# A change to a kernel

A Trainium2 kernel in raw Bass. Each change is traced through the code before it is run; then its result is given, and at the end why.

## The inputs

From the reference program:

~~~python
kernel_name = 'mk_conv_attn_hybrid_d2_conv_nchw512_r4_e4db18'
~~~

The reference program's inputs, by name, type and shape:

~~~text
x: float32 [16, 128, 32, 32]
L0_conv_gamma: float32 [1]
L0_conv_beta: float32 [1]
L1_attn_Wq: float32 [128, 128]
L1_attn_Wk: float32 [128, 128]
L1_attn_Wv: float32 [128, 128]
L1_attn_Wo: float32 [128, 128]
L1_attn_bo: float32 [128]
L1_ffn_gate_w: float32 [4, 128]
L1_ffn_thr_w: float32 [1, 128]
L1_ffn_fc1_w: float32 [4, 128, 128]
L1_ffn_lora_A: float32 [4, 128, 16]
L1_ffn_lora_B: float32 [4, 16, 128]
L1_ffn_fc2_w: float32 [4, 128, 128]
~~~

## The kernel

This version passes the check below. Parts that the changes do not touch are left out, as marked.

~~~python
import math
from contextlib import ExitStack
import concourse.bass as bass
from concourse import mybir
F32 = mybir.dt.float32
BF16 = mybir.dt.bfloat16
ALU = mybir.AluOpType
ACT = mybir.ActivationFunctionType
AX = mybir.AxisListType
P = 128
B = 16
# ... lines 12 to 17 stand in the diff
EPS_LOG = 1e-8
GROUP = 4
EPS_GN = 1e-5
TINY = 1e-30
TINY_LOG = 1e-18
SQUARINGS = 7
TAYLOR = [1.0 / math.factorial(n) for n in range(7)]
QUADS = B // 4
class Memory:
    pass
class Count:
    def __init__(self, sem, base=0):
        self.sem, self.base, self.n = sem, base, 0
    def up(self, ins, by=1):
        self.n += by
        ins.then_inc(self.sem, by)
        return self.value()
    def value(self):
        return self.base + self.n
def chained(eng, count, ins):
    hold(eng, count.sem, count.up(ins))
def hold(eng, sem, value):
    eng.wait_ge(sem, value)
    eng.sem_inc(Passed.sem, 1)
class Passed:
    sem = None
def refine_root(nc, eng, sem, at, root, of, spare):
    nc.vector.reciprocal(spare, root).then_inc(sem, 1)
    eng.wait_ge(sem, at + 1)
    nc.vector.tensor_tensor(spare, spare, of, ALU.mult).then_inc(sem, 1)
# ... lines 48 to 52 left out
def constants(nc, mem):
    with ExitStack() as ctx:
        filled = ctx.enter_context(nc.semaphore("filled"))
        block = ctx.enter_context(nc.Block())
        @block.gpsimd
        def _(pool):
            nc.gpsimd.memset(mem.ident[:], 0.0).then_inc(filled, 1)
# ... lines 60 to 67 left out
            nc.gpsimd.affine_select(out=mem.ident[:], in_=mem.ident[:], compare_op=ALU.not_equal, fill=1.0,
# ... lines 69 to 80 left out
def column_norms(nc, mem, sems, base):
    squares_ready, squares_used, norms_summed = sems
    def act_part(act, source_ready, ready_at, norms_ready):
        for c in range(4):
# ... lines 85 to 87 left out
            nc.scalar.activation(mem.product[c % 2][:, :].rearrange("p (m n) -> p m n", m=4),
                                 mem.even[:, 4 * c:4 * c + 4, :], ACT.Square).then_inc(squares_ready, 1)
# ... lines 90 to 92 left out
    def collect(act, c, norms_ready):
        act.wait_ge(norms_summed, base * 4 + c + 1)
        nc.scalar.activation(mem.weights[:, c // 2, 0, 4 * (c % 2):4 * (c % 2) + 4, :],
                             mem.dots[c % 2][:, 0:4 * S].rearrange("p (m j) -> p m j", m=4),
                             ACT.Copy).then_inc(norms_ready, 1)
    def pe_part(pe, norms_ready, ready_base):
        for c in range(4):
# ... lines 100 to 102 left out
            sq = mem.product[c % 2][:, :].rearrange("p (mj r) -> p mj r", r=S)
            for r in range(S):
                last = nc.tensor.matmul(mem.dots[c % 2][:, 0:4 * S], mem.ident[:], sq[:, :, r],
# ... lines 106 to 108 left out
def normalise(nc, mem, x_dram):
    with ExitStack() as ctx:
        def sem(name):
            return ctx.enter_context(nc.semaphore(name))
        loaded, step, act_done, pe_done = sem("x_loaded"), sem("prep_step"), sem("prep_act"), sem("prep_pe")
# ... lines 114 to 116 left out
        sums = ctx.enter_context(nc.sbuf_tensor("sums", [P, 4, B], F32))
        ps = mem.dots[0]
        block = ctx.enter_context(nc.Block())
        tr = "p m (c r) -> p m r c"
        @block.sync
        def _(sp):
            sp.dma_start(mem.odd[:], x_dram).then_inc(loaded, 16)
# ... lines 124 to 132 left out
        def _(act):
            act.wait_ge(step, 2)
            scratch = mem.work[:].rearrange("p s (m n) -> p (s m) n", n=N)
            for m in range(B):
                if m >= 12:
                    act.wait_ge(squared, m - 11)
                nc.scalar.activation(scratch[:, m % 12, :], mem.even[:, m, :], ACT.Square,
# ... lines 140 to 147 left out
        def _(dve):
            dve.wait_ge(loaded, 16)
            nc.vector.tensor_reduce(sums[:, 0, :], mem.odd[:], AX.X, ALU.add).then_inc(step, 1)
            dve.wait_ge(pe_done, 1)
            nc.vector.tensor_tensor(mem.even[:], mem.odd[:],
# ... lines 153 to 155 left out
            nc.vector.tensor_tensor(mem.odd[:].rearrange("p m (r c) -> p m r c", r=S),
                                    mem.even[:].rearrange("p m (r c) -> p m r c", r=S),
                                    mem.even[:].rearrange(tr, c=S), ALU.add).then_inc(step, 1)
# ... lines 159 to 166 left out
            nc.vector.tensor_tensor(mem.even[:], mem.odd[:],
# ... lines 168 to 170 left out
            for h in range(2):
                last = nc.vector.tensor_reduce(sums[:, 2, HB * h:HB * h + HB], mem.weights[:, h, 0], AX.X, ALU.add)
# ... lines 173 to 176 left out
            diag = mem.even[:, :, 0:N:S + 1]
            nc.vector.tensor_tensor(diag, diag, mem.shift[:].rearrange("p (m n) -> p m n", n=1).broadcast_to([P, B, S]),
                                    ALU.add).then_inc(step, 1)
def jacobi(nc, mem):
    with ExitStack() as ctx:
        def sem(name):
            return ctx.enter_context(nc.semaphore(name))
        def small(name, *shape):
            return ctx.enter_context(nc.sbuf_tensor(name, [P, 2] + list(shape), F32))
        twice_dot = small("twice_dot", HB, PAIRS)
        weighed = small("weighed", HB, 2, PAIRS)
        cross = small("cross", HB, PAIRS)
        gap = small("gap", HB, PAIRS)
        radicand = small("radicand", HB, PAIRS)
        root = small("root", HB, PAIRS)
        gap_abs = small("gap_abs", HB, PAIRS)
        gap_sign = small("gap_sign", 2, HB, PAIRS)
        inverse = small("inverse", HB, PAIRS)
        ratio = small("ratio", 2, HB, PAIRS)
        coef = small("coef", HB, 2, PAIRS)
        secant = small("secant", HB, PAIRS)
        cosine = small("cosine", HB, PAIRS)
        moved = small("moved", 2, HB, S)
        scale = small("scale", HB, S)
        prod_ready = [sem(f"prod_ready{h}") for h in range(2)]
        dots_done = [sem(f"dots_done{h}") for h in range(2)]
        dot_read = [sem(f"dot_read{h}") for h in range(2)]
        cross_ready = [sem(f"cross_ready{h}") for h in range(2)]
        gap_ready = [sem(f"gap_ready{h}") for h in range(2)]
        root_ready = [sem(f"root_ready{h}") for h in range(2)]
        sum_ready = [sem(f"sum_ready{h}") for h in range(2)]
        inverse_ready = [sem(f"inverse_ready{h}") for h in range(2)]
        act_step = sem("act_step")
        coef_ready = [sem(f"coef_ready{h}") for h in range(2)]
        sec_ready = [sem(f"sec_ready{h}") for h in range(2)]
# ... lines 212 to 217 stand in the diff
        scale_ready = sem("scale_ready")
        scaled = sem("scaled")
        norms_ready = sem("norms_ready")
        norm_sems = (sem("squares_ready"), None, sem("norms_summed"))
        dve_step, pool_step = sem("dve_step"), sem("pool_step")
        DVE_STEPS, POOL_STEPS, ACT_STEPS = 8, 22, 6
        def columns(buf, h):
            return buf[:, HB * h:HB * h + HB, :].rearrange("p m (j r) -> p m j r", r=S)
        def paired(buf, h):
            return buf[:, HB * h:HB * h + HB, :].rearrange("p m (s j r) -> p m s j r", s=2, r=S)
        def swapped(t):
            return t[:, :, ::-1]
        def over_sides(t):
            return t.rearrange("p m (s j) -> p m s j", s=1).broadcast_to([P, HB, 2, PAIRS])
        def twice(t):
            return t.rearrange("p m (s j) -> p s m j", s=1).broadcast_to([P, 2, HB, PAIRS])
        def places(src, dst):
            inner = dst[:, :, 2:S - 2]
# ... lines 236 to 256 stand in the diff
                        ins = nc.vector.tensor_tensor(to, a, b, ALU.add)
                        if n < 2:
                            step.up(ins)
# ... lines 260 to 266 stand in the diff
                    products(h, mem.even)
                with dve.Fori(0, ROUNDS // 2) as i:
                    round_(k0 + i * 2, mem.even, mem.odd)
                    round_(k0 + i * 2 + 1, mem.odd, mem.even)
# ... lines 271 to 276 stand in the diff
                                             lambda: nc.vector.tensor_tensor(w[:, h, 1], w[:, h, 1], moved[:, h, 0], ALU.mult))):
                        ins().then_inc(left_over, 1)
                        dve.wait_ge(left_over, sw * 6 + h * 3 + n + 1)
                    sb = scale[:, h].rearrange("p m (j r) -> p m j r", r=1).broadcast_to([P, HB, S, S])
                    nc.vector.tensor_tensor(columns(mem.even, h), columns(mem.odd, h), sb, ALU.mult).then_inc(scaled, 1)
                dve.wait_ge(scaled, sw * 2 + 2)
# ... lines 283 to 303 stand in the diff
                    nc.scalar.activation(gap_abs[:, h], gap[:, h], ACT.Abs)
                    nc.scalar.activation(gap_sign[:, h, 1], gap[:, h], ACT.Sign, bias=mem.tiny[:])
                    nc.scalar.activation(gap_sign[:, h, 0], gap[:, h], ACT.Sign, scale=-1.0, bias=mem.minus_tiny[:])
                    act.wait_ge(dots_done[h], k + 1)
                    nc.scalar.activation(twice_dot[:, h].rearrange("p m j -> p (m j)"), mem.dots[h][:, 0:P], ACT.Copy,
                                         scale=2.0).then_inc(dot_read[h], 1)
                    act.wait_ge(cross_ready[h], k + 1)
                    chained(act, step, nc.scalar.activation(root[:, h], radicand[:, h], ACT.Ln, bias=mem.tiny_log[:]))
                    nc.scalar.activation(root[:, h], root[:, h], ACT.Exp, scale=0.5).then_inc(root_ready[h], 1)
                    act.wait_ge(sum_ready[h], k + 1)
                    chained(act, step, nc.scalar.activation(inverse[:, h], root[:, h], ACT.Ln))
                    nc.scalar.activation(inverse[:, h], inverse[:, h], ACT.Exp, scale=-1.0).then_inc(inverse_ready[h], 1)
# ... lines 316 to 333 stand in the diff
                    act.wait_ge(scale_log, sw * 2 + h + 1)
                    nc.scalar.activation(scale[:, h], scale[:, h], ACT.Exp, scale=0.5).then_inc(scale_ready, 1)
                column_norms(nc, mem, norm_sems, sw)[0](act, scaled, (sw * 2 + 1, sw * 2 + 2), norms_ready)
        @block.gpsimd
        def _(pool):
            def round_(k):
                step = Count(pool_step, k * POOL_STEPS)
                for h in range(2):
                    w = mem.weights[:, h, 1].rearrange("p m (s j) -> p m s j", s=2)
                    norm = mem.weights[:, h, 0].rearrange("p m (s j) -> p m s j", s=2)
                    chained(pool, step, nc.gpsimd.tensor_tensor(gap[:, h], norm[:, :, 1], norm[:, :, 0], ALU.subtract))
                    nc.gpsimd.tensor_tensor(radicand[:, h], gap[:, h], gap[:, h], ALU.mult).then_inc(gap_ready[h], 1)
                    hold(pool, dot_read[h], k + 1)
                    chained(pool, step, nc.gpsimd.tensor_tensor(weighed[:, h], swapped(w), over_sides(twice_dot[:, h]),
                                                                ALU.mult))
                    chained(pool, step, nc.gpsimd.tensor_tensor(cross[:, h], weighed[:, h, :, 0], weighed[:, h, :, 1],
                                                                ALU.mult))
                    nc.gpsimd.tensor_tensor(radicand[:, h], radicand[:, h], cross[:, h], ALU.add).then_inc(cross_ready[h], 1)
                    hold(pool, root_ready[h], k + 1)
                    nc.gpsimd.tensor_tensor(root[:, h], root[:, h], gap_abs[:, h], ALU.add).then_inc(sum_ready[h], 1)
                    hold(pool, inverse_ready[h], k + 1)
                    chained(pool, step, nc.gpsimd.tensor_tensor(ratio[:, h], twice(inverse[:, h]), gap_sign[:, h], ALU.mult))
                    by_pair = ratio[:, h].rearrange("p s m j -> p m s j")
                    nc.gpsimd.tensor_tensor(coef[:, h], weighed[:, h], by_pair, ALU.mult).then_inc(coef_ready[h], 1)
                    hold(pool, coef_ready[h], k + 1)
                    chained(pool, step, nc.gpsimd.tensor_tensor(secant[:, h], coef[:, h, :, 0], coef[:, h, :, 1], ALU.mult))
                    nc.gpsimd.tensor_tensor(secant[:, h], mem.one[:], secant[:, h], ALU.subtract).then_inc(sec_ready[h], 1)
                    mv = moved[:, h].rearrange("p k m (s j) -> p k m s j", s=2)
                    chained(pool, step, nc.gpsimd.tensor_tensor(cross[:, h], cross[:, h], mem.half[:], ALU.mult))
                    chained(pool, step, nc.gpsimd.tensor_tensor(mv[:, 0], over_sides(cross[:, h]), by_pair, ALU.mult))
                    step.up(nc.gpsimd.tensor_tensor(mv[:, 0], mv[:, 0], norm, ALU.add))
                    hold(pool, cos_ready[h], k + 1)
                    chained(pool, step, nc.gpsimd.tensor_tensor(secant[:, h], secant[:, h], cosine[:, h], ALU.mult))
                    chained(pool, step, nc.gpsimd.tensor_tensor(secant[:, h], mem.two[:], secant[:, h], ALU.subtract))
                    chained(pool, step, nc.gpsimd.tensor_tensor(cosine[:, h], cosine[:, h], secant[:, h], ALU.mult))
                    nc.gpsimd.tensor_tensor(mv[:, 1], w, over_sides(cosine[:, h]), ALU.mult).then_inc(moved_ready[h], 1)
                    hold(pool, weights_ready[h], k + 1)
            for h in range(2):
                nc.gpsimd.memset(mem.weights[:, h, 1], 1.0).then_inc(ones_ready, 1)
            pool.wait_ge(ones_ready, 2)
            with pool.Fori(0, SWEEPS) as sw:
                with pool.Fori(0, ROUNDS) as i:
                    round_(sw * ROUNDS + i)
                hold(pool, left_over, sw * 6 + 6)
                hold(pool, norms_ready, sw * 4 + 4)
def logarithm(nc, mem):
    with ExitStack() as ctx:
        def sem(name):
            return ctx.enter_context(nc.semaphore(name))
        def per_column(name):
            return ctx.enter_context(nc.sbuf_tensor(name, [P, 2, HB, S], F32))
        true_square, true_length, hat_length = (per_column(n) for n in ("true_square", "true_length", "hat_length"))
        height, root_height, spare = (per_column(n) for n in ("height", "root_height", "log_spare"))
        factor = ctx.enter_context(nc.sbuf_tensor("factor", [P, B, S], F32))
        banks = mem.banks
        spectrum, step = sem("spectrum"), sem("log_step")
# ... lines 390 to 392 left out
        stage = mem.product[0].rearrange("p (r q j) -> p r q j", q=4, j=S)
        tcol = mem.work[:, 1].rearrange("p (k r) -> p k r", r=S)
        logs = mem.odd[:].rearrange("p (a b) n -> p a (b n)", a=QUADS)
        hat_square, left_over = mem.weights[:, :, 0], mem.weights[:, :, 1]
        fac2 = factor[:].rearrange("p (h m) c -> p h m c", h=2)
        block = ctx.enter_context(nc.Block())
        @block.scalar
        def _(act):
# ... lines 401 to 407 left out
            with act.Fori(0, QUADS) as g:
                for b in range(8):
                    act.wait_ge(turned, g * 8 + b + 1)
                    nc.scalar.activation(tcol[:, :, 4 * b:4 * b + 4],
                                         banks[b % 4][:].rearrange("p (r k) -> p k r", r=4), ACT.Copy).then_inc(turned_out, 1)
                for b in range(0, 8, 2):
                    act.wait_ge(formed, g * 8 + b + 1)
                    nc.scalar.activation(logs[:, g, 512 * b:512 * b + 512], banks[4 + b % 4][:], ACT.Copy)\
                        .then_inc(formed_out[0], 1)
        @block.vector
        def _(dve):
# ... lines 419 to 422 left out
            sh = mem.shift[:].rearrange("p (h m n) -> p h m n", h=2, n=1).broadcast_to([P, 2, HB, S])
# ... lines 424 to 433 left out
            with dve.Fori(0, QUADS) as g:
                fb = factor[:, bass.ds(g * 4, 4), :].rearrange("p q (j r) -> p q j r", r=1).broadcast_to([P, 4, S, S])
                src = mem.even[:, bass.ds(g * 4, 4), :].rearrange("p q (j r) -> p q j r", r=S)
                nc.vector.tensor_tensor(stage.rearrange("p r q j -> p q j r"), src, fb, ALU.mult).then_inc(staged, 1)
# ... lines 438 to 442 left out
            nc.vector.tensor_reduce(factor[:, 0, :], mem.odd[:].rearrange("p a (b n) -> p n (a b)", n=S), AX.X,
                                    ALU.add).then_inc(summed, 1)
        @block.tensor
        def _(pe):
            with pe.Fori(0, QUADS) as g:
                hold(pe, staged, g + 1)
                for b in range(8):
                    if b >= 4:
                        hold(pe, turned_out, g * 8 + b - 3)
                    for r in range(4):
                        last = nc.tensor.matmul(banks[b % 4][:, P * r:P * r + P],
                                                stage[:, 4 * b + r].rearrange("p q j -> p (q j)"), mem.ident[:],
# ... lines 455 to 469 left out
def quad_products(nc, bank, left, right, first):
    for k in range(16):
        for q in range(4):
            rows = slice(S * q, S * q + S)
            last = nc.tensor.matmul(bank[rows, S * k:S * k + S], left[rows, first + k, :], right[rows, first + k, :],
                                    start=True, stop=True)
    return last
def exponential(nc, mem, gamma_dram, beta_dram):
    TM = 32
# ... lines 479 to 481 left out
    with ExitStack() as ctx:
        def sem(name):
            return ctx.enter_context(nc.semaphore(name))
        def tile(name):
            return ctx.enter_context(nc.sbuf_tensor(name, [P, TM, S], F32))
        a1, a2, a3, low, high = (tile(n) for n in ("a1", "a2", "a3", "low", "high"))
        power = [tile("power0"), tile("power1")]
        scal = ctx.enter_context(nc.sbuf_tensor("scal", [P, 4], F32))
        offset = ctx.enter_context(nc.sbuf_tensor("offset", [P, S], F32))
        eye = ctx.enter_context(nc.sbuf_tensor("eye", [P, 2, S], F32))
        loaded, step, eyes = sem("gb_loaded"), sem("exp_step"), sem("eyes")
# ... lines 493 to 495 left out
        banks = mem.banks
        logs = mem.odd[:].rearrange("p m n -> p (m n)")
        block = ctx.enter_context(nc.Block())
# ... lines 499 to 506 left out
        def _(pool):
            for n, v in enumerate((c[0], c[3])):
# ... lines 509 to 511 left out
            for k, v in enumerate((c[0], c[3])):
# ... lines 513 to 518 left out
        def _(dve):
# ... lines 520 to 529 left out
            with dve.Fori(0, TILES) as t:
# ... lines 531 to 535 left out
                chained(dve, k, nc.vector.scalar_tensor_tensor(high[:], a1[:], c[4], over(eye[:, 1]), ALU.mult, ALU.add))
                dve.wait_ge(copied, t * (2 * STEPS) + 2)
                nc.vector.scalar_tensor_tensor(low[:], a2[:], c[2], low[:], ALU.mult, ALU.add)
                chained(dve, k, nc.vector.scalar_tensor_tensor(high[:], a2[:], c[5], high[:], ALU.mult, ALU.add))
# ... lines 540 to 547 left out
        def _(act):
            with act.Fori(0, TILES) as t:
                for n in range(STEPS):
# ... lines 551 to 553 left out
                    for g in range(2):
                        act.wait_ge(product_done, t * (2 * STEPS) + 2 * n + g + 1)
                        src = banks[2 * (n % 4) + g][:]
# ... lines 557 to 560 left out
                        nc.scalar.activation(out, src, ACT.Copy).then_inc(copied, 1 if n != 1 or g == 0 else 1)
# ... lines 562 to 566 left out
        def _(pe):
            with pe.Fori(0, TILES) as t:
                for n in range(STEPS):
                    left, right = {0: (a1, a1), 1: (a1, a2), 2: (a3, high)}.get(n, (power[(n - 1) % 2],) * 2)
                    for g in range(2):
                        if n == 0:
                            hold(pe, a_ready, t + 1)
                        elif n == 2:
# ... lines 575 to 578 left out
def back_to_channels(nc, mem, x_dram):
    with ExitStack() as ctx:
        def sem(name):
            return ctx.enter_context(nc.semaphore(name))
        loaded, staged, turned, added = sem("x_again"), sem("back_staged"), sem("back_turned"), sem("back_added")
        stage = [mem.work[:, n].rearrange("p (c k) -> p c k", k=P) for n in range(2)]
        powers = mem.odd[:].rearrange("p (g b) n -> p g (b n)", g=QUADS)
        banks = mem.banks
        block = ctx.enter_context(nc.Block())
        @block.sync
        def _(sp):
            sp.dma_start(mem.even[:], x_dram).then_inc(loaded, 16)
# ... lines 591 to 594 left out
        def _(act):
            with act.Fori(0, QUADS) as g:
                nc.scalar.activation(stage[0].rearrange("p c k -> p k c"),
                                     powers[:, g, :].rearrange("p (k c) -> p k c", c=S), ACT.Copy).then_inc(staged, 1)
                act.wait_ge(turned, g * 8 + 8)
        @block.tensor
        def _(pe):
            with pe.Fori(0, QUADS) as g:
                hold(pe, staged, g + 1)
                for b in range(8):
                    if b >= 4:
                        hold(pe, added, g * 8 + b - 3)
                    for n in range(4):
                        last = nc.tensor.matmul(banks[b % 4][:, P * n:P * n + P], stage[0][:, 4 * b + n, :], mem.ident[:],
# ... lines 609 to 612 left out
        def _(dve):
            dve.wait_ge(loaded, 16)
            with dve.Fori(0, QUADS) as g:
                for b in range(8):
                    dve.wait_ge(turned, g * 8 + b + 1)
                    d = mem.even[:, bass.ds(g * 4, 4), :].rearrange("p q (r c) -> p q r c", c=S)[:, :, :, 4 * b:4 * b + 4]
# ... lines 619 to 621 left out
HEADS = 8
DH = P // HEADS
SLOT = 32
GROUPS = 2
QB = N // 2
# ... lines 627 to 640 left out
class Tiles:
    def __init__(self, sb):
# ... lines 643 to 656 left out
        self.ident = sb("w_ident", [P, P], BF16)
# ... lines 658 to 690 left out
def load_weights(nc, mem, w, dram):
    with ExitStack() as ctx:
        def sem(name):
            return ctx.enter_context(nc.semaphore(name))
        cleared, loaded, turned, copied, selected = (sem(n) for n in ("w_cleared", "w_loaded", "w_turned", "w_copied",
                                                                      "w_selected"))
        gates = ctx.enter_context(nc.sbuf_tensor("gates", [EXPERTS + 1, P], F32))
# ... lines 698 to 700 left out
        banks = mem.banks
        DMAS = 3 + 8 + 1 + 1 + 1 + 1 + 1 + 4 + 1
        block = ctx.enter_context(nc.Block())
        pads = (w.wo[:], w.lora_a[:], lora_bt, w.select[:], w.stack_q[:], w.stack_k[:])
        @block.gpsimd
        def _(pool):
# ... lines 707 to 720 left out
            for stack, parts in ((w.stack_q, PARTS_Q), (w.stack_k, PARTS_K)):
                for term, part in enumerate(parts):
                    to = stack[:, :, part, DH * term:DH * term + DH]
                    nc.gpsimd.affine_select(out=to, in_=to, compare_op=ALU.not_equal, fill=1.0, base=0,
# ... lines 725 to 727 left out
            nc.gpsimd.tensor_copy(w.ident[:], mem.ident[:]).then_inc(selected, 1)
# ... lines 729 to 750 left out
        def _(pe):
            pe.wait_ge(loaded, 16 * DMAS)
            for e in range(EXPERTS):
                nc.tensor.matmul(banks[0][:, P * e:P * e + P], fc1[:, e, :], mem.ident[:], start=True, stop=True)
                nc.tensor.matmul(banks[1][:, P * e:P * e + P], fc2[:, e, :], mem.ident[:], start=True, stop=True)
                nc.tensor.matmul(banks[2][:, RANK * e:RANK * e + RANK], lora_b[:, e, :], mem.ident[0:RANK, 0:RANK],
                                 start=True, stop=True)
            nc.tensor.matmul(banks[3][:, 0:EXPERTS + 1], gates[:], mem.ident[0:EXPERTS + 1, 0:EXPERTS + 1],
# ... lines 759 to 834 left out
def image_pass(nc, mem, w, s, out_dram, general):
    banks = mem.banks
    first = B if general else 0
    def tokens(b):
        return mem.even[:, bass.ds(b - first, 1), :].rearrange("p m n -> p (m n)")
    def norm_pe(pe, n, source):
# ... lines 841 to 849 left out
        for t in range(KT):
            last = nc.tensor.matmul(banks[t // 4][:, P * (t % 4):P * (t % 4) + P],
                                    w.root_wide[:, t, :], mem.ident[:], start=True, stop=True)
# ... lines 853 to 881 left out
    def project_pe(pe, b):
# ... lines 883 to 892 left out
        for c in range(CHUNKS):
            which, h, k = c // 16, c // 2 % HEADS, c % 2
# ... lines 895 to 902 left out
            stack = (w.stack_q, w.stack_k)[which]
            for part in range(3):
                last = nc.tensor.matmul(banks[STACK_BANKS[c % 4]][0:DEPTH, :], stack[:, h, part, :],
                                        w.parts[:, which, part, QB * k:QB * k + QB], start=(part == 0), stop=(part == 2))
# ... lines 907 to 911 left out
    def part_of(c, part):
        return w.parts[:, c // 2, part, QB * (c % 2):QB * (c % 2) + QB]
    def stack_to(c):
        which, h, k = c // 16, c // 2 % HEADS, c % 2
        return (w.q, w.k)[which][0:DEPTH, h, QB * k:QB * k + QB]
    def factor_of(c):
        return float(DH) ** -0.5 if c < 2 else 1.0
    def project_act(act, b):
        for c in range(4):
            act.wait_ge(s.projected, b * 3 + c // 2 + 1)
            nc.scalar.activation(part_of(c, 0), banks[c][:], ACT.Copy, scale=factor_of(c)).then_inc(s.first_parts, 1)
        for c in range(4):
            act.wait_ge(s.first_rests, b * 4 + c + 1)
            nc.scalar.activation(part_of(c, 1), rests(c), ACT.Copy).then_inc(s.second_parts, 1)
        act.wait_ge(s.projected, b * 3 + 3)
        for n in range(2):
            last = nc.scalar.activation(w.v[:, 4 * n:4 * n + 4, :, 0:DH],
                                        banks[4 + n][:].rearrange("p (t h d) -> p t h d", t=4, d=DH), ACT.Copy)
        last.then_inc(s.v_out, 1)
        for c in range(0, CHUNKS, 2):
            act.wait_ge(s.stacked, b * CHUNKS + c + 1)
            nc.scalar.activation(stack_to(c), banks[STACK_BANKS[c % 4]][0:DEPTH, :], ACT.Copy).then_inc(s.stack_out_act, 1)
# ... lines 934 to 944 left out
    def slot(j):
        return slice(SLOT * j, SLOT * j + SLOT)
# ... lines 947 to 956 left out
    def fast_pe(pe, b):
        base = b * UNITS
        for u in range(UNITS + 1):
            for i in range(16):
                if u < UNITS:
# ... lines 962 to 964 left out
                    elif i == 0 and u >= 1:
# ... lines 966 to 986 left out
            if u < UNITS:
                hold(pe, s.max_spread, base + u + 1)
                for i in range(16):
                    t, j = i // 4, i % 4
                    last = nc.tensor.matmul(banks[j][DEPTH:DEPTH + SHIFT_ROWS, P * t:P * t + P], w.shift[:, i, :],
                                            w.ident[:], start=True, stop=True)
# ... lines 993 to 1005 left out
    def finish_act(act, n, done, done_at):
        act.wait_ge(done, done_at)
        nc.scalar.activation(w.o[:], banks[7][:], ACT.Copy).then_inc(s.gathered, 1)
# ... lines 1009 to 1030 left out
    def shift_act(act, b, u):
        g, qb = where(u)
        act.wait_ge(s.max_turned, b * UNITS + u + 1)
        for j in range(4):
            last = nc.scalar.activation(w.q[DEPTH:DEPTH + SHIFT_ROWS, 4 * g + j, QB * qb:QB * qb + QB],
                                        banks[j][DEPTH:DEPTH + SHIFT_ROWS, :], ACT.Copy)
        last.then_inc(s.shifted, 1)
    def fast_dve(dve, b):
        for u in range(UNITS):
# ... lines 1040 to 1047 left out
            chained(dve, k, nc.vector.tensor_reduce(w.top[:], w.best[:, :, :, 0], AX.X, ALU.max))
            rest, part = w.minus, w.shift
            chained(dve, k, nc.vector.tensor_scalar(rest[:, 0], w.top[:], -1.0, None, ALU.mult))
            chained(dve, k, nc.vector.tensor_copy(part[:, :, 0], rest[:, 0]))
            chained(dve, k, nc.vector.tensor_tensor(rest[:, 1], rest[:, 0], part[:, :, 0], ALU.subtract))
            chained(dve, k, nc.vector.tensor_copy(part[:, :, 1], rest[:, 1]))
            nc.vector.tensor_tensor(part[:, :, 2], rest[:, 1], part[:, :, 1], ALU.subtract).then_inc(s.max_spread, 1)
            chained(dve, k, nc.vector.tensor_reduce(w.eighth[:], w.best[:, :, :, 7], AX.X, ALU.max))
            k.up(nc.vector.tensor_tensor(w.eighth[:], w.eighth[:], w.top[:], ALU.subtract))
            chained(dve, k, nc.vector.tensor_scalar(w.top[:], w.top[:], -MARGIN, None, ALU.add))
            k.up(nc.vector.scalar_tensor_tensor(w.widest[:, 0], w.eighth[:], MARGIN, w.widest[:, 0], ALU.add, ALU.max))
            near = w.best[:].rearrange("p i o e -> p i (o e)")
            chained(dve, k, nc.vector.tensor_tensor(near, near, w.top[:].rearrange("p (i n) -> p i n", n=1)
                                                    .broadcast_to([P, 16, 8 * OCTANTS]), ALU.is_gt))
            chained(dve, k, nc.vector.tensor_reduce(w.eighth[:], near, AX.X, ALU.add))
            chained(dve, k, nc.vector.scalar_tensor_tensor(w.widest[:, 1], w.eighth[:], -float(TOPK), w.widest[:, 1],
# ... lines 1064 to 1067 left out
    def general_pe(pe, b):
        for u in range(UNITS):
            g, _ = where(u)
            for i in range(16):
                n = 16 * u + i
                if n >= 2:
                    hold(pe, s.g_copied, (b - first) * 64 + n - 1)
                score_pe(pe, b, u, i, None)
                hold(pe, s.g_masked, (b - first) * 64 + n + 1)
                if n >= 1:
                    hold(pe, s.g_turned_out, (b - first) * 64 + n)
                for kt in range(KT):
                    last = nc.tensor.matmul(banks[4 + kt // 4][:, P * (kt % 4):P * (kt % 4) + P],
                                            w.masked[:, P * kt:P * kt + P], mem.ident[:], start=True, stop=True)
                last.then_inc(s.g_turned, 1)
                hold(pe, s.g_turned_out, (b - first) * 64 + n + 1)
# ... lines 1084 to 1091 left out
    def general_act(act, b):
        for u in range(UNITS):
            for i in range(16):
                n = 16 * u + i
                act.wait_ge(s.scored, b * 64 + n + 1)
                for k in range(2):
                    last = nc.scalar.activation(w.scores[:, QB * k:QB * k + QB], banks[2 * (i % 2) + k][:], ACT.Copy)
                last.then_inc(s.g_copied, 1)
                act.wait_ge(s.g_ranked, (b - first) * 64 + n + 1)
                nc.scalar.activation(w.masked, w.scores, ACT.Exp, bias=w.minus_top[:]).then_inc(s.g_exp, 1)
                act.wait_ge(s.g_turned, (b - first) * 64 + n + 1)
                if n >= 1:
                    act.wait_ge(s.g_pv, (b - first) * 64 + n)
                for k in range(2):
                    last = nc.scalar.activation(w.turned[:, 4 * k:4 * k + 4, :].rearrange("p k n -> p (k n)"),
                                                banks[4 + k][:], ACT.Copy)
# ... lines 1108 to 1110 left out
            finish_act(act, b * UNITS + u, s.g_pv, (b - first) * 64 + 16 * u + 16)
    def general_dve(dve, b):
        for u in range(UNITS):
            for i in range(16):
                n = 16 * u + i
                hold(dve, s.g_copied, (b - first) * 64 + n + 1)
                k = Count(s.rank_steps, ((b - first) * 64 + n) * 8)
                source = w.scores
                for r in range(TOPK // 8):
                    chained(dve, k, nc.vector.max(w.eight[:, r, :], source))
                    chained(dve, k, nc.vector.match_replace(w.rest, w.eight[:, r, :], source, NEGATIVE))
                    source = w.rest
                nc.vector.tensor_scalar(w.minus_top[:], w.eight[:, 0, 0:1], -1.0, None, ALU.mult).then_inc(s.g_ranked, 1)
                dve.wait_ge(s.g_exp, (b - first) * 64 + n + 1)
# ... lines 1125 to 1134 left out
    def join_dve(dve, b):
        dve.wait_ge(s.joined, b + 1)
        with_b(dve, b)
        for k in range(2):
            part = slice(QB * k, QB * k + QB)
            last = nc.vector.scalar_tensor_tensor(w.t[:, part], banks[4 + k][:], w.bo[:], tokens(b)[:, part],
# ... lines 1141 to 1144 left out
    def experts_pe(pe, b):
# ... lines 1146 to 1167 left out
        for t in range(KT):
            last = nc.tensor.matmul(banks[6 + t // 4][0:LORA, P * (t % 4):P * (t % 4) + P], w.gate_wide[:, t, :],
                                    mem.ident[:], start=True, stop=True)
# ... lines 1171 to 1175 left out
    def experts_act(act, b):
# ... lines 1177 to 1183 left out
        for k in range(2):
            act.wait_ge(s.low, b * 2 + k + 1)
            last = nc.scalar.activation(w.low[:, k, :], banks[4 + k][0:LORA, :], ACT.Copy)
        last.then_inc(s.low_out, 1)
    GATE_STEPS = 13
    def experts_dve(dve, b):
# ... lines 1190 to 1197 left out
        chained(dve, k, nc.vector.tensor_reduce(w.gate_sum[:], logits, AX.X, ALU.max))
        chained(dve, k, nc.vector.tensor_tensor(gate, logits, over(w.gate_sum[:]), ALU.subtract))
# ... lines 1200 to 1204 left out
        chained(dve, k, nc.vector.tensor_reduce(w.gate_sum[:], gate, AX.X, ALU.add))
        k.up(nc.vector.reciprocal(w.threshold[:], w.threshold[:]))
        chained(dve, k, nc.vector.reciprocal(w.gate_sum[:], w.gate_sum[:]))
        chained(dve, k, nc.vector.tensor_tensor(gate, gate, over(w.gate_sum[:]), ALU.mult))
        chained(dve, k, nc.vector.tensor_tensor(gate, gate, over(w.threshold[:]), ALU.subtract))
        chained(dve, k, nc.vector.tensor_scalar(gate, gate, 0.0, None, ALU.max))
        chained(dve, k, nc.vector.tensor_reduce(w.gate_sum[:], gate, AX.X, ALU.add))
        chained(dve, k, nc.vector.scalar_tensor_tensor(w.gate_sum[:], w.gate_sum[:], 0.0, w.gate_sum[:], ALU.is_equal,
                                                       ALU.add))
        chained(dve, k, nc.vector.reciprocal(w.gate_sum[:], w.gate_sum[:]))
# ... lines 1215 to 1225 left out
        for n in range(2):
            part = slice(QB * n, QB * n + QB)
            last = nc.vector.tensor_tensor(w.t[:, part], w.t[:, part], banks[n][:], ALU.add)
# ... lines 1229 to 1251 left out
    def sp_image(sp, b):
        sp.wait_ge(s.finished, b + 1)
        sp.dma_start(out_dram[:, bass.ds(b - first, 1), :], w.t[:].rearrange("p (m n) -> p m n", m=1)).then_inc(s.stored, 16)
    return pe_image, act_image, dve_image, sp_image
def attention_and_experts(nc, mem, w, out_dram):
    with ExitStack() as ctx:
        s = PassSemaphores(lambda name: ctx.enter_context(nc.semaphore(name)))
        usual, general = (image_pass(nc, mem, w, s, out_dram, which) for which in (False, True))
        widest_ready, widest_turned, flag_ready = (ctx.enter_context(nc.semaphore(n)) for n in
                                                   ("widest_ready", "widest_turned", "flag_ready"))
        block = ctx.enter_context(nc.Block())
        def once(eng, n):
            with eng.Fori(0, B) as b:
                usual[n](eng, b)
        def again(eng, n):
            eng.wait_ge(flag_ready, 1)
            flag = eng.value_load(mem.flag[0:1, 0:1], min_val=0, max_val=1)
            with eng.If(flag > 0):
                with eng.Fori(B, 2 * B) as b:
# ... lines 1271 to 1274 left out
        def _(pe):
            once(pe, 0)
            pe.wait_ge(widest_ready, 1)
            nc.tensor.matmul(mem.banks[0][0:1, 0:P], w.top[:, 0:1], mem.ident[:], start=True, stop=True)\
# ... lines 1279 to 1296 left out
        def _(sp):
            sp.sem_inc(s.stored, 16)
            once(sp, 3)
            sp.wait_ge(s.stored, 16 * (B + 1))
            again(sp, 3)
def hybrid_kernel(nc, dram, out):
    x_dram = dram["x"].rearrange("b c h w -> c b (h w)")
    out_dram = out.rearrange("b c h w -> c b (h w)")
    with ExitStack() as ctx:
        mem = Memory()
        def sb(name, shape, dtype=F32):
            return ctx.enter_context(nc.sbuf_tensor(name, shape, dtype))
        mem.flag = ctx.enter_context(nc.sbuf_tensor("flag", [1, 1], mybir.dt.int32))
        mem.ident = sb("ident", [P, P])
        mem.group = sb("group", [P, P])
        mem.quad_mean = sb("quad_mean", [P, P])
        mem.tiny = sb("tiny", [P, 1])
        mem.eps_gn = sb("eps_gn", [P, 1])
        mem.minus_tiny, mem.tiny_log = sb("minus_tiny", [P, 1]), sb("tiny_log", [P, 1])
# ... lines 1316 to 1322 stand in the diff
        with ExitStack() as first:
            mem.odd = first.enter_context(nc.sbuf_tensor("odd", [P, B, N], F32))
            with ExitStack() as spectral:
                mem.weights = spectral.enter_context(nc.sbuf_tensor("weights", [P, 2, 2, HB, S], F32))
                mem.work = spectral.enter_context(nc.sbuf_tensor("work", [P, 3, HB * PAIRS * S], F32))
                mem.product = [mem.work[:, 0], mem.work[:, 2]]
                normalise(nc, mem, x_dram)
                jacobi(nc, mem)
                logarithm(nc, mem)
            exponential(nc, mem, dram["gamma"], dram["beta"])
            mem.work = first.enter_context(nc.sbuf_tensor("work2", [P, 2, HB * PAIRS * S], F32))
            back_to_channels(nc, mem, x_dram)
        w = Tiles(sb)
        load_weights(nc, mem, w, dram)
        attention_and_experts(nc, mem, w, out_dram)
INPUTS = dict(x="x", gamma="L0_conv_gamma", beta="L0_conv_beta", wq="L1_attn_Wq", wk="L1_attn_Wk", wv="L1_attn_Wv",
              wo="L1_attn_Wo", bo="L1_attn_bo", gate="L1_ffn_gate_w", thr="L1_ffn_thr_w", fc1="L1_ffn_fc1_w",
              lora_a="L1_ffn_lora_A", lora_b="L1_ffn_lora_B", fc2="L1_ffn_fc2_w")
def kernel(**inputs):
    import numpy as np
# ... lines 1343 to 1353 left out
~~~

## The check

Each version is built for the chip and then run in the instruction-level simulator with its race detector on. The run must end, and the outputs must be finite and agree with the reference within bounds. A version can fail by a data race, a semaphore race, a deadlock, NaN or inf, wrong values, a read of memory that it has not written, or a refusal by the build. The simulator fills memory that was never written with NaN and refuses most reads of bytes that still belong to an earlier tile.

## Change 1, to the kernel above

~~~diff
--- before.py
+++ after.py
@@ -12,6 +12,7 @@
 S = 32
 N = S * S
 HB = B // 2
+BY_PE = 2
 PAIRS = S // 2
 ROUNDS = S - 1
 SWEEPS = 6
@@ -212,6 +213,9 @@
         cos_ready = [sem(f"cos_ready{h}") for h in range(2)]
         moved_ready = [sem(f"moved_ready{h}") for h in range(2)]
         weights_ready = [sem(f"weights_ready{h}") for h in range(2)]
+        part_ready = [sem(f"part_ready{h}") for h in range(2)]
+        rotated_ready = [sem(f"rotated_ready{h}") for h in range(2)]
+        rotated_out = [sem(f"rotated_out{h}") for h in range(2)]
         ones_ready = sem("ones_ready")
         left_over = sem("left_over")
         scale_log = sem("scale_log")
@@ -236,21 +240,33 @@
             return [(inner, src[:, :, :, 1:PAIRS - 1]), (dst[:, :, 0:2], src[:, :, :, 0]),
                     (dst[:, :, S - 1:S - 3:-1], src[:, :, :, PAIRS - 1])]
         block = ctx.enter_context(nc.Block())
+        mine, others = slice(0, HB - BY_PE), slice(HB - BY_PE, HB)
+        rotated = mem.psum[:, 2:2 + 2 * BY_PE, :].rearrange("p (m s) (j r) -> p m s j r", s=2, r=S)
+        def partners(h):
+            part = (mem.work[:, 0:2] if h == 0 else mem.work[:, 2:0:-1])
+            return part.rearrange("p s (m j r) -> p m s j r", m=HB, r=S)
         @block.vector
         def _(dve):
-            def products(h, buf):
+            def products(h, buf, put_at=None):
                 g = paired(buf, h)
-                nc.vector.tensor_tensor(mem.product[h][:, :].rearrange("p (m j r) -> p m j r", m=HB, r=S),
-                                        g[:, :, 0], g[:, :, 1], ALU.mult).then_inc(prod_ready[h], 1)
+                product = mem.product[h][:, :].rearrange("p (m j r) -> p m j r", m=HB, r=S)
+                for which in (mine, others):
+                    if which is others and put_at is not None:
+                        dve.wait_ge(rotated_out[h], put_at)
+                    nc.vector.tensor_tensor(product[:, which], g[:, which, 0], g[:, which, 1], ALU.mult)\
+                        .then_inc(prod_ready[h], 1)
             def round_(k, src, dst, last=False):
                 step = Count(dve_step, k * DVE_STEPS)
                 for h in range(2):
-                    part = (mem.work[:, 0:2] if h == 0 else mem.work[:, 2:0:-1])
-                    part = part.rearrange("p s (m j r) -> p m s j r", m=HB, r=S)
+                    part = partners(h)
                     dve.wait_ge(coef_ready[h], k + 1)
                     cb = coef[:, h].rearrange("p m s (j r) -> p m s j r", r=1).broadcast_to([P, HB, 2, PAIRS, S])
-                    chained(dve, step, nc.vector.tensor_tensor(part, swapped(paired(src, h)), cb, ALU.mult))
-                    g, d = paired(src, h), columns(dst, h)
+                    partner = swapped(paired(src, h))
+                    nc.vector.tensor_tensor(part[:, others], partner[:, others], cb[:, others], ALU.mult)\
+                        .then_inc(part_ready[h], 1)
+                    part = part[:, mine]
+                    chained(dve, step, nc.vector.tensor_tensor(part, partner[:, mine], cb[:, mine], ALU.mult))
+                    g, d = paired(src, h)[:, mine], columns(dst, h)[:, mine]
                     for n, ((to, a), (_, b)) in enumerate(zip(places(g, d), places(part, d))):
                         if n == 0:
                             to = to.rearrange("p m (s j) r -> p m s j r", s=2)
@@ -260,7 +276,7 @@
                         else:
                             chained(dve, step, ins)
                     if not last:
-                        products(h, dst)
+                        products(h, dst, k + 1)
             with dve.Fori(0, SWEEPS) as sw:
                 k0 = sw * ROUNDS
                 for h in range(2):
@@ -271,6 +287,7 @@
                 round_(k0 + ROUNDS - 1, mem.even, mem.odd, last=True)
                 w = mem.weights
                 for h in range(2):
+                    dve.wait_ge(rotated_out[h], (sw + 1) * ROUNDS)
                     dve.wait_ge(scale_ready, sw * 2 + h + 1)
                     for n, ins in enumerate((lambda: nc.vector.tensor_tensor(moved[:, h, 0], scale[:, h], scale[:, h], ALU.mult),
                                              lambda: nc.vector.reciprocal(moved[:, h, 0], moved[:, h, 0]),
@@ -283,21 +300,46 @@
                 dve.wait_ge(norms_ready, sw * 4 + 4)
         @block.tensor
         def _(pe):
-            def round_(k):
-                for h in range(2):
-                    hold(pe, prod_ready[h], k + 1)
-                    pr = mem.product[h][:, :].rearrange("p (mj r) -> p mj r", r=S)
-                    for r in range(S):
-                        last = nc.tensor.matmul(mem.dots[h][:, 0:P], mem.ident[:], pr[:, :, r],
-                                                start=(r == 0), stop=(r == S - 1))
-                    last.then_inc(dots_done[h], 1)
+            def dots(k, h):
+                hold(pe, prod_ready[h], (k + 1) * 2)
+                pr = mem.product[h][:, :].rearrange("p (mj r) -> p mj r", r=S)
+                for r in range(S):
+                    last = nc.tensor.matmul(mem.dots[h][:, 0:P], mem.ident[:], pr[:, :, r],
+                                            start=(r == 0), stop=(r == S - 1))
+                last.then_inc(dots_done[h], 1)
+            def rotate(k, h, src):
+                hold(pe, part_ready[h], k + 1)
+                for m in range(HB - BY_PE, HB):
+                    for side in range(2):
+                        to = mem.banks[2 + 2 * (m - HB + BY_PE) + side]
+                        for n, of in enumerate((paired(src, h), partners(h))):
+                            last = nc.tensor.matmul(to, mem.ident[:], of[:, m, side].rearrange("p j r -> p (j r)"),
+                                                    start=(n == 0), stop=(n == 1))
+                last.then_inc(rotated_ready[h], 1)
+            def round_(k, src, before):
+                dots(k, 0)
+                if before is not None:
+                    rotate(k - 1, 1, before)
+                dots(k, 1)
+                rotate(k, 0, src)
             with pe.Fori(0, SWEEPS) as sw:
-                with pe.Fori(0, ROUNDS) as i:
-                    round_(sw * ROUNDS + i)
+                k0 = sw * ROUNDS
+                round_(k0, mem.even, None)
+                with pe.Fori(0, ROUNDS // 2) as i:
+                    round_(k0 + i * 2 + 1, mem.odd, mem.even)
+                    round_(k0 + i * 2 + 2, mem.even, mem.odd)
+                rotate(k0 + ROUNDS - 1, 1, mem.even)
                 column_norms(nc, mem, norm_sems, sw)[1](pe, norms_ready, sw * 4)
         @block.scalar
         def _(act):
-            def round_(k):
+            def put_rotated(k, h, dst):
+                act.wait_ge(rotated_ready[h], k + 1)
+                for n, (to, a) in enumerate(places(rotated, columns(dst, h)[:, others])):
+                    if n == 0:
+                        to = to.rearrange("p m (s j) r -> p m s j r", s=2)
+                    last = nc.scalar.activation(to, a, ACT.Copy)
+                last.then_inc(rotated_out[h], 1)
+            def round_(k, src, dst, first=False):
                 step = Count(act_step, k * ACT_STEPS)
                 for h in range(2):
                     act.wait_ge(gap_ready[h], k + 1)
@@ -316,18 +358,26 @@
                     act.wait_ge(sec_ready[h], k + 1)
                     chained(act, step, nc.scalar.activation(cosine[:, h], secant[:, h], ACT.Ln))
                     nc.scalar.activation(cosine[:, h], cosine[:, h], ACT.Exp, scale=-1.0).then_inc(cos_ready[h], 1)
+                    if h == 1:
+                        put_rotated(k, 0, dst)
+                    elif not first:
+                        put_rotated(k - 1, 1, src)
                     act.wait_ge(moved_ready[h], k + 1)
-                    src = moved[:, h].rearrange("p k m (s j) -> p (k m) s j", s=2)
-                    dst = mem.weights[:, h].rearrange("p k m c -> p (k m) c")
-                    for n, (to, a) in enumerate(places(src, dst)):
+                    now = moved[:, h].rearrange("p k m (s j) -> p (k m) s j", s=2)
+                    then = mem.weights[:, h].rearrange("p k m c -> p (k m) c")
+                    for n, (to, a) in enumerate(places(now, then)):
                         if n == 0:
                             to = to.rearrange("p m (s j) -> p m s j", s=2)
                         last = nc.scalar.activation(to, a, ACT.Copy)
                     last.then_inc(weights_ready[h], 1)
             nc.scalar.preload_act_table_set("natural_log_exp_and_others")
             with act.Fori(0, SWEEPS) as sw:
-                with act.Fori(0, ROUNDS) as i:
-                    round_(sw * ROUNDS + i)
+                k0 = sw * ROUNDS
+                round_(k0, mem.even, mem.odd, first=True)
+                with act.Fori(0, ROUNDS // 2) as i:
+                    round_(k0 + i * 2 + 1, mem.odd, mem.even)
+                    round_(k0 + i * 2 + 2, mem.even, mem.odd)
+                put_rotated(k0 + ROUNDS - 1, 1, mem.odd)
                 for h in range(2):
                     act.wait_ge(weights_ready[h], (sw + 1) * ROUNDS)
                     nc.scalar.activation(scale[:, h], mem.weights[:, h, 1], ACT.Ln).then_inc(scale_log, 1)
@@ -1316,7 +1366,8 @@
         mem.one, mem.two, mem.half = (sb(n, [P, HB, PAIRS]) for n in ("one", "two", "half"))
         mem.shift = sb("shift", [P, B])
         mem.even = sb("even", [P, B, N])
-        mem.banks = [ctx.enter_context(nc.psum_tensor(f"bank{i}", [P, 512], F32)) for i in range(8)]
+        mem.psum = ctx.enter_context(nc.psum_tensor("psum", [P, 8, 512], F32))
+        mem.banks = [mem.psum[:, i, :] for i in range(8)]
         mem.dots = mem.banks[0:2]
         Passed.sem = ctx.enter_context(nc.semaphore("passed"))
         constants(nc, mem)
~~~

### Trace

1. Hunks in order.
   - `BY_PE = 2`: a constant for the split of HB = 8 matrices.
   - Six new semaphores: `part_ready[h]`, `rotated_ready[h]`, `rotated_out[h]`.
   - `mine` = 0..5, `others` = 6..7. `rotated` views PSUM banks 2..5. `partners(h)` views `mem.work` slots (0,1) for h=0 and (2,1) for h=1.
   - DVE `products`: two increments of `prod_ready[h]`, with a wait on `rotated_out[h]` between them.
   - DVE `round_`: partner products for `others` first (`part_ready`), then the `mine` product and sums.
   - DVE after the sweep's last round: a new wait on `rotated_out[h]`.
   - PE: `dots`, `rotate` (banks 2..5), and a new order with a lag of one half.
   - ACT: `put_rotated` writes `columns(dst, h)[:, others]` from banks 2..5.
   - PSUM: one tensor [P, 8, 512], with `banks` as slices of it.

2. PSUM allocation and operands. 8 × 512 × 4 = 16384 bytes per partition, the full 8 banks, the same amount as the eight old tensors. `mem.banks[i]` is now an AP of [P, 512]. Each `rotate` matmul writes 512 fp32, one bank, which the Trainium skill's PSUM page allows, with `start=(n == 0)` clearing only that bank. For m=6, sides 0/1 go to banks 2/3; for m=7 to 4/5. `"p (m s) (j r)"` with s=2 reads the same mapping. ACT reading PSUM and writing fp32 SBUF is legal. Shapes agree: for n=0, `to` is [P,2,2,14,32] and `a` is [P,2,2,14,32]. This closes.

3. Counts. Per sweep DVE calls `products` once initially per h and once in each of rounds 0..29, so 31 × 2 = 62 increments. `hold(pe, prod_ready[h], (k + 1) * 2)`: k=0 wants 2, k=30 wants 62, and the next sweep's k=31 wants 64, met by its initial products. `part_ready`, `rotated_ready` and `rotated_out` each rise once per round: 31 per sweep. PE rounds are 1 + 15·2 = 31; ACT likewise. `DVE_STEPS` = 8: per h one chained product, two `up`s and one chained sum make 4, twice 8. `part_ready` does not use `step`. Counts close.

4. Does the new cycle of waits deadlock? Round k, DVE h=0 stops at `rotated_out[0] >= k+1`. ACT gives that after `cos_ready[1]` of round k, which needs `dots_done[1]`, which needs `prod_ready[1] >= 2(k+1)`. Those came in DVE's round k-1 after `rotated_out[1] >= k`, given by ACT in round k at h=0 by `put_rotated(k - 1, 1, src)`. That needs PE `rotate(k-1, 1)`, placed between `dots(k,0)` and `dots(k,1)`, and `part_ready[1] >= k`, already sent. `dots(k,0)` needs `prod_ready[0]` from round k-1, available before DVE's h=1. At k=0, `first=True` and `before=None` skip the lagged half. No cycle.

5. `mem.even`/`mem.odd`, half `others`. ACT writes dst only after `rotated_ready`, after PE read src and the partner products; DVE's read of src precedes `part_ready`. DVE's product over `others` of dst follows `rotated_out[h] >= k+1`, and so does the next round's partner read. `rotate(k-1,1,before)` reads the buffer that round k writes; its writer for those columns, `put_rotated(k,1,..)`, comes later behind another PE turn. After the sweep, `dve.wait_ge(rotated_out[h], (sw + 1) * ROUNDS)` precedes the write of `columns(mem.even, h)`. These close.

6. `mem.work`, ordinary round. PE `rotate(k,0)` reads slots 0 and 1, matrices 6..7. DVE then overwrites slot 0 with `product[:, others]`, after `dve.wait_ge(rotated_out[h], put_at)` = k+1. ACT reached that increment through `rotated_ready[0]`, so PE is done. DVE h=1 then writes slots 2 and 1, ordered by the same wait. For round k+1, h=0, slot 1 was read by `rotate(k,1)`; the wait on `rotated_out[1] >= k+1` in `products(1, dst, k+1)` comes first. Ordinary rounds close.

7. `mem.work`, last round: k=30 in sweep 0, `last=True`. The line `if not last: products(h, dst, k + 1)` is skipped, and with it the only wait on `rotated_out[0] >= 31` inside the round. Does something else order DVE's h=1 write behind PE's read for h=0?
   - DVE h=0 writes slots 0 and 1 (matrices 6..7) and raises `part_ready[0]` to 31.
   - PE: `dots(30,1)`, then `rotate(30,0)`, which reads slot 1 for side 1 of both matrices.
   - DVE h=1 waits only for `coef_ready[1] >= 31`, then writes `part[:, others]` into slots 2 and 1: the same bytes of slot 1.
   - Back from `coef_ready[1]`: Pool held `inverse_ready[1]`, `root_ready[1]` and `dot_read[1]`; ACT's `dot_read[1]` follows `dots_done[1]`. That increment sits on the last matmul of `dots(30,1)`, before `rotate(30,0)`.
   - Pool's earlier hold on `weights_ready[0] >= 31` goes back to ACT's h=0 part, which contains `put_rotated(29, 1, ..)`, not `put_rotated(30, 0, ..)`. ACT runs the latter only after `cos_ready[1]`, later than `coef_ready[1]`.
   
   So no chain runs from the end of `rotate(30,0)` to DVE's write. The new wait after `round_(..., last=True)` comes too late. PE has eight fp32 512-column matmuls to do while ACT and Pool do about ten small operations, so an actual overlap is plausible as well. This is an unordered write after read on SBUF.

8. Banks 2..5. Ordinary round: `rotate(k,1)` overwrites what `rotate(k,0)` produced. PE first holds `prod_ready[0] >= 2(k+2)` in `dots(k+1,0)`, whose second increment follows `rotated_out[0] >= k+1`, so ACT has read. `rotate(k,0)` after `rotate(k-1,1)` is covered by `dots(k,1)`, whose `prod_ready[1]` follows `rotated_out[1] >= k`. Last round: `rotate(k0 + ROUNDS - 1, 1, mem.even)` has no `dots` before it and holds only `part_ready[1] >= 31`. DVE raises that after `coef_ready[1]`, not after `rotated_out[0]`. ACT's `put_rotated(30,0)` reads the banks after `cos_ready[1]`, with no wait by PE for it. PE may overwrite or touch the same bank while ACT reads: the Trainium skill's PSUM page says that such a pair on one bank and quadrant collides, with wrong data read. A second unordered pair with the same cause.

9. The rest. `column_norms` by ACT writes `mem.product` after `scaled`, which follows both `rotated_out` waits. `scale`, `moved` and `weights` keep their old waits. The logarithm phase's banks follow the block end. No semaphore has two incrementing engines among the new ones.

10. Weighing. Rounds 0..29 are ordered; round 30 of the first sweep leaves slot 1 of `mem.work` unordered between PE's read and DVE's write, and then banks 2..5 between ACT's read and PE's write. Both exist by the semaphores on any schedule. The slot 1 pair comes first. The forecast is that the race detector reports a data race.

Verdict before the run: it fails with a data race (chance of passing: 5 in 100).

### Result

The version failed with a data race.

~~~text
RaceCondition: Single-core race (core 0)
WRITE(work) without proper synchronization with prior op READ(work) which is PE instruction #2726, but this WRITE is only synchronized with PE instructions through #2722.
Prior Instruction I-986 :  PE Matmult out=[dt.float32@psum_set+1536:[[4096, 128], [1, 512]]] in=[dt.float32@work_set+7168:[[12288, 128], [1, 512]], dt.float32@ident_set:[[128, 128], [1, 128]]] start_tensor_calc=False stop_tensor_calc=True tile_size=(128, 128) tile_position=(0, 0) 
Current Instruction I-642 : DVE TensorTensor wait:S[coef_ready1]>=R[DVE_tmp_621] out=[dt.float32@work_set+11264:[[12288, 128], [512, 2], [-4096, 2], [1, 512]]] in=[dt.float32@even_set+14848:[[16384, 128], [1024, 2], [-512, 2], [1, 512]], dt.float32@coef_set+448:[[512, 128], [1, 64], [0, 32]]] op=AluOpType.mult  update:S[part_ready1]++1
~~~

## Trying a fix

Step 7 found this fault: I-986 reads work+7168, slot 1 of matrix 6, in `rotate(30, 0)`; I-642 rewrites it behind `coef_ready1`, ordered only through #2722. DVE needs `rotated_out[0]` between the last round's halves, which also orders step 8's banks.

~~~diff
--- before.py
+++ after.py
@@ -278,4 +278,6 @@
                     if not last:
                         products(h, dst, k + 1)
+                    elif h == 0:
+                        dve.wait_ge(rotated_out[h], k + 1)
             with dve.Fori(0, SWEEPS) as sw:
                 k0 = sw * ROUNDS
~~~

ACT raises `rotated_out[0]` after PE's reads and its own reads of banks 2 to 5, so DVE's slot 1 write and PE's `rotate(k0 + ROUNDS - 1, 1, mem.even)` behind `part_ready[1]` both become ordered. No deadlock: `cos_ready[1]` and `rotated_ready[0]` need nothing further from DVE. The count is k + 1 in every sweep. A hidden fault at the sweep boundary or in a later phase remains the main risk. Chance of passing: 87 in 100.

The patched version passed the check.

The pass confirms that a wait on `rotated_out[0]` between the last round's halves removes the reported race; the patched version was not run on a chip. The patch cures the fault and keeps the change. In that round DVE's second half starts only after ACT's `put_rotated` for half 0, so that overlap goes, and the later wait on `rotated_out[0]` becomes redundant. No run tested the bank pair alone.

## Why change 1 failed

The deciding rule is the race detector's: a write needs a chain of waits from the end of every earlier read of its bytes on another engine. The Trainium skill's architecture overview also calls unsynced concurrent access a real hazard, so the result on a chip could be wrong; whether the two overlap there was not tested. Before the change these lines needed no such wait: in `jacobi`, slot 1 was used by DVE alone.

The trace in hindsight. The forecast was right, and step 7 decided it. One reason in step 9 is false: the first `scaled` increment of a sweep follows only the wait on `rotated_out[0]`, since the wait on `rotated_out[1]` comes in the next pass of DVE's loop, and ACT's `column_norms` is given `sw * 2 + 1` as its first value. The closing still holds, because ACT itself runs `put_rotated(k0 + ROUNDS - 1, 1, mem.odd)`, with its wait on `rotated_ready[1]`, before `column_norms`. The pass of the patched version supports the closings in steps 3 to 6 and 9, in the simulator only. Step 8's second pair is not named by the message. The patched version does not have it: `part_ready[1]` now follows `rotated_out[0]` in the last round, so PE's hold covers the banks. Step 7's remark that overlap is plausible is a timing guess, not run.

To carry over. When a change moves part of a loop's work to another engine and its buffer-release wait sits inside a call that the last iteration skips, check which wait still orders the shared scratch slots and PSUM banks in that last iteration.
